# Reworked prologue of a fused attention and FFN kernel: eight-deep input buffering, normalisation on ScalarE, and per-column-group rotary work for the first head pair

A Trainium2 kernel in raw Bass for eight cores, reviewed for correctness before it was run.

## The reference

~~~python
import numpy as np
import jax
import jax.numpy as jnp
def _softmax(x, axis=-1):
    return jax.nn.softmax(x, axis=axis)
def _gelu(x):
    return jax.nn.gelu(x, approximate=True)
def _silu(x):
    return jax.nn.silu(x)
def _sigmoid(x):
    return jax.nn.sigmoid(x)
def _layernorm(x, axis=-1, eps=1e-5):
    m = jnp.mean(x, axis=axis, keepdims=True)
    v = jnp.var(x, axis=axis, keepdims=True)
    return (x - m) / jnp.sqrt(v + eps)
def _scatter_add(tgt, idx, src, axis=0):
    return tgt.at[idx].add(src)
def _segment_sum(src, seg, n):
    return jax.ops.segment_sum(src, seg, n)
kernel_name = 'mk_recurrent_d1_jaxref_1024_8ab2b6'
def setup_inputs(seed: int = 0):
    np.random.seed(seed)
    _w = jnp.asarray
    def _L0_attn_setup():
        import jax, jax.numpy as jnp
        import numpy as np
        D_MODEL = 1024
        NUM_HEADS = 16
        D_K = D_MODEL // NUM_HEADS
        ROPE_THETA = 10000.0
        def _apply_rope(t):
            S, dk = (t.shape[-2], t.shape[-1])
            inv_freq = 1.0 / ROPE_THETA ** (jnp.arange(0, dk, 2) / dk)
            angles = jnp.outer(jnp.arange(S), inv_freq)
            cos = jnp.repeat(jnp.cos(angles), 2, axis=-1).astype(t.dtype)
            sin = jnp.repeat(jnp.sin(angles), 2, axis=-1).astype(t.dtype)
            t_even = t[..., 0::2]
            t_odd = t[..., 1::2]
            t_rot = jnp.stack([-t_odd, t_even], axis=-1).reshape(t.shape)
            return t * cos + t_rot * sin
        key = jax.random.key(seed)
        kx, kq, kk, kv, ko = jax.random.split(key, 5)
        B, S = (4, 2048)
        std = (2.0 / (D_MODEL + D_MODEL)) ** 0.5
        def w(k):
            return jax.random.truncated_normal(k, -3.0, 3.0, (D_MODEL, D_MODEL), jnp.float32) * std
        return {'x': jax.random.normal(kx, (B, S, D_MODEL), jnp.float32), 'Wq': w(kq), 'Wk': w(kk), 'Wv': w(kv), 'Wo': w(ko)}
    _L0_attn_in = _L0_attn_setup()
    def _L0_ffn_setup():
        import jax, jax.numpy as jnp
        import numpy as np
        B, S, H, F, G = (8, 2048, 1024, 4096, 128)
        EPS = 1e-05
        def _dequant(q, scales, g):
            K, N = q.shape
            w = (q.astype(jnp.float32) - 128.0).reshape(K // g, g, N) * scales[:, None, :]
            return w.reshape(K, N)
        key = jax.random.key(seed)
        ks = jax.random.split(key, 8)
        x = jax.random.normal(ks[0], (B, S, H), dtype=jnp.float32)
        ln_gamma = jnp.ones((H,), jnp.float32)
        ln_beta = jnp.zeros((H,), jnp.float32)
        fc1_q = jax.random.randint(ks[1], (H, F), 0, 256, dtype=jnp.int32)
        fc2_q = jax.random.randint(ks[2], (F, H), 0, 256, dtype=jnp.int32)
        fc1_scales = jax.random.uniform(ks[3], (H // G, F), jnp.float32) * 0.02 + 0.001
        fc2_scales = jax.random.uniform(ks[4], (F // G, H), jnp.float32) * 0.02 + 0.001
        fc1_bias = jax.random.normal(ks[5], (F,), jnp.float32) * 0.02
        fc2_bias = jax.random.normal(ks[6], (H,), jnp.float32) * 0.02
        return {'x': x, 'ln_gamma': ln_gamma, 'ln_beta': ln_beta, 'fc1_q': fc1_q, 'fc1_scales': fc1_scales, 'fc1_bias': fc1_bias, 'fc2_q': fc2_q, 'fc2_scales': fc2_scales, 'fc2_bias': fc2_bias}
    _L0_ffn_in = _L0_ffn_setup()
    _d = {
        "L0_attn_x": _L0_attn_in["x"],
        "L0_attn_Wq": _L0_attn_in["Wq"],
        "L0_attn_Wk": _L0_attn_in["Wk"],
        "L0_attn_Wv": _L0_attn_in["Wv"],
        "L0_attn_Wo": _L0_attn_in["Wo"],
        "L0_ffn_ln_gamma": _L0_ffn_in["ln_gamma"],
        "L0_ffn_ln_beta": _L0_ffn_in["ln_beta"],
        "L0_ffn_fc1_q": _L0_ffn_in["fc1_q"],
        "L0_ffn_fc1_scales": _L0_ffn_in["fc1_scales"],
        "L0_ffn_fc1_bias": _L0_ffn_in["fc1_bias"],
        "L0_ffn_fc2_q": _L0_ffn_in["fc2_q"],
        "L0_ffn_fc2_scales": _L0_ffn_in["fc2_scales"],
        "L0_ffn_fc2_bias": _L0_ffn_in["fc2_bias"],
    }
    _x0 = _d["L0_attn_x"]
    _d["L0_attn_x"] = jax.random.normal(jax.random.fold_in(jax.random.key(seed), 1), (8, 2048, 1024), dtype=_x0.dtype)
    del _x0
    return _d
def reference(L0_attn_x, L0_attn_Wq, L0_attn_Wk, L0_attn_Wv, L0_attn_Wo, L0_ffn_ln_gamma, L0_ffn_ln_beta, L0_ffn_fc1_q, L0_ffn_fc1_scales, L0_ffn_fc1_bias, L0_ffn_fc2_q, L0_ffn_fc2_scales, L0_ffn_fc2_bias):
    def _L0_attn_ref(x, Wq, Wk, Wv, Wo):
        import jax, jax.numpy as jnp
        import numpy as np
        D_MODEL = 1024
        NUM_HEADS = 16
        D_K = D_MODEL // NUM_HEADS
        ROPE_THETA = 10000.0
        def _apply_rope(t):
            S, dk = (t.shape[-2], t.shape[-1])
            inv_freq = 1.0 / ROPE_THETA ** (jnp.arange(0, dk, 2) / dk)
            angles = jnp.outer(jnp.arange(S), inv_freq)
            cos = jnp.repeat(jnp.cos(angles), 2, axis=-1).astype(t.dtype)
            sin = jnp.repeat(jnp.sin(angles), 2, axis=-1).astype(t.dtype)
            t_even = t[..., 0::2]
            t_odd = t[..., 1::2]
            t_rot = jnp.stack([-t_odd, t_even], axis=-1).reshape(t.shape)
            return t * cos + t_rot * sin
        B, S, D = x.shape
        H, dk = (NUM_HEADS, D_K)
        q = jnp.einsum('bsi,io->bso', x, Wq).reshape(B, S, H, dk).swapaxes(1, 2)
        k = jnp.einsum('bsi,io->bso', x, Wk).reshape(B, S, H, dk).swapaxes(1, 2)
        v = jnp.einsum('bsi,io->bso', x, Wv).reshape(B, S, H, dk).swapaxes(1, 2)
        q = _apply_rope(q)
        k = _apply_rope(k)
        scores = jnp.einsum('bhqd,bhkd->bhqk', q, k) / dk ** 0.5
        causal = jnp.tril(jnp.ones((S, S), dtype=bool))
        scores = jnp.where(causal, scores, -jnp.inf)
        attn = jax.nn.softmax(scores, axis=-1)
        out = jnp.einsum('bhqk,bhkd->bhqd', attn, v)
        out = out.swapaxes(1, 2).reshape(B, S, D)
        return jnp.einsum('bsi,io->bso', out, Wo)
    def _L0_ffn_ref(x, ln_gamma, ln_beta, fc1_q, fc1_scales, fc1_bias, fc2_q, fc2_scales, fc2_bias):
        import jax, jax.numpy as jnp
        import numpy as np
        B, S, H, F, G = (8, 2048, 1024, 4096, 128)
        EPS = 1e-05
        def _dequant(q, scales, g):
            K, N = q.shape
            w = (q.astype(jnp.float32) - 128.0).reshape(K // g, g, N) * scales[:, None, :]
            return w.reshape(K, N)
        residual = x
        mu = jnp.mean(x, axis=-1, keepdims=True)
        var = jnp.mean(jnp.square(x - mu), axis=-1, keepdims=True)
        h = (x - mu) * jax.lax.rsqrt(var + EPS) * ln_gamma + ln_beta
        hf = h.reshape(-1, H)
        w1 = _dequant(fc1_q, fc1_scales, G)
        y = hf @ w1 + fc1_bias
        y = jax.nn.silu(y)
        w2 = _dequant(fc2_q, fc2_scales, G)
        z = y @ w2 + fc2_bias
        return residual + 0.5 * z.reshape(residual.shape)
    x = L0_attn_x
    xn = _layernorm(x, axis=-1)
    s = _L0_attn_ref(xn, L0_attn_Wq, L0_attn_Wk, L0_attn_Wv, L0_attn_Wo)
    g = _silu(_L0_ffn_ref(xn, L0_ffn_ln_gamma, L0_ffn_ln_beta, L0_ffn_fc1_q, L0_ffn_fc1_scales, L0_ffn_fc1_bias, L0_ffn_fc2_q, L0_ffn_fc2_scales, L0_ffn_fc2_bias))
    x = x + s * g
    return x
~~~

## The kernel before

This version passed the check below.

Parts that the change does not touch are left out, as marked.

~~~python
import numpy as np
import ml_dtypes
from contextlib import ExitStack
import concourse.bass as bass
import concourse.mybir as mybir
from concourse.bass_utils import run_bass_kernel_spmd
F32 = mybir.dt.float32
BF16 = mybir.dt.bfloat16
I32 = mybir.dt.int32
AF = mybir.ActivationFunctionType
ALU = mybir.AluOpType
AX = mybir.AxisListType
S = 2048
D = 1024
H = 16
DK = 64
F = 4096
NT = S // 128
NCH = D // 128
NFC = F // 128
NP = H // 2
EPS = 1e-5
LN8 = float(np.log(0.125))
BASE = 16896
TOP = 229344
class Eng:
    def __init__(self, sem):
# ... lines 28 to 30 left out
        self.seen = {}
    def do(self, fn):
        self.items.append(fn)
    def tick(self, fn):
        self.n += 1
        self.items.append(lambda e: fn(e).then_inc(self.sem, 1))
        return (self.sem, self.n)
    def wait(self, *toks):
        for tok in toks:
            if tok is None:
# ... lines 41 to 44 left out
            self.seen[sem.num] = v
            self.items.append(lambda e, sem=sem, v=v: e.wait_ge(sem, v))
    def dma(self, slot, out, in_):
        slot.n += 16
        self.items.append(lambda e: e.dma_start(out=out, in_=in_).then_inc(slot.sem, 16))
        return (slot.sem, slot.n)
class Slot:
    def __init__(self, sem):
        self.sem = sem
        self.n = 0
def fap(t, dims, offset=0):
    return bass.AP(t, offset, [[t.shape[1], 128]] + [list(d) for d in dims])
def build_nc():
    nc = bass.Bass("TRN2", target_bir_lowering=False)
    nc.sbuf_base = TOP
    x_d = nc.dram_tensor("x", [S, D], F32, kind="ExternalInput")
    wq_d = nc.dram_tensor("wq", [NP * 128, D], F32, kind="ExternalInput")
    wk_d = nc.dram_tensor("wk", [NP * 128, D], F32, kind="ExternalInput")
    wv_d = nc.dram_tensor("wv", [D, D], F32, kind="ExternalInput")
    wo_d = nc.dram_tensor("wo", [D, D], F32, kind="ExternalInput")
    gam_d = nc.dram_tensor("ln_gamma", [128, NCH], F32, kind="ExternalInput")
    bet_d = nc.dram_tensor("ln_beta", [128, NCH], F32, kind="ExternalInput")
    q1_d = nc.dram_tensor("fc1_q", [NFC * 128, D], I32, kind="ExternalInput")
    s1_d = nc.dram_tensor("fc1_scales", [NFC, D], F32, kind="ExternalInput")
    b1_d = nc.dram_tensor("fc1_bias", [128, NFC], F32, kind="ExternalInput")
    q2_d = nc.dram_tensor("fc2_q", [F, D], I32, kind="ExternalInput")
    s2_d = nc.dram_tensor("fc2_scales", [NFC, D], F32, kind="ExternalInput")
    b2_d = nc.dram_tensor("fc2_bias", [D], F32, kind="ExternalInput")
    ths_d = nc.dram_tensor("ths", [128, S], F32, kind="ExternalInput")
    thc_d = nc.dram_tensor("thc", [128, S], F32, kind="ExternalInput")
    idn_d = nc.dram_tensor("ident", [128, 128], F32, kind="ExternalInput")
    msk_d = nc.dram_tensor("cmask", [128, 128], F32, kind="ExternalInput")
    out_d = nc.dram_tensor("out", [S, D], F32, kind="ExternalOutput")
    y_d = nc.dram_tensor("y_spill", [8 * 128, NFC * 256], BF16, kind="Internal")
    w1_d = nc.dram_tensor("w1_deq", [NFC * 128, D], BF16, kind="Internal")
    w2_d = nc.dram_tensor("w2_deq", [F, D], BF16, kind="Internal")
    g2_d = nc.dram_tensor("g2_row", [16, 128], F32, kind="Internal")
    def at(name, cols, dt, off):
        return nc.alloc_sbuf_tensor_at(name, [128, cols], dt, offset=off).ap().tensor
    pos = [BASE]
    def const(name, cols, dt, size):
        off = pos[0]
        pos[0] += (cols * size + 31) // 32 * 32
        return at(name, cols, dt, off)
    gam = const("gam", NCH, F32, 4)
    bet = const("bet", NCH, F32, 4)
    b1 = const("b1", NFC, F32, 4)
    b2h = const("b2h", D, F32, 4)
    idn = const("idn", 128, BF16, 2)
    idn_f = const("idn_f", 128, F32, 4)
    msk = const("msk", 128, BF16, 2)
    ones64 = const("ones64", 64, BF16, 2)
    hsel = const("hsel", 32, BF16, 2)
    ones_row = const("ones_row", 128, BF16, 2)
    mv = const("mv", 2 * NT, F32, 4)
    bst = const("bst", 24, F32, 4)
    r1 = const("r1", NT, F32, 4)
    lnv = const("lnv", NT, F32, 4)
    g2t = const("g2t", NT, F32, 4)
    g2b = const("g2b", 128, F32, 4)
    eps = const("eps", 1, F32, 4)
    ln8 = const("ln8", 1, F32, 4)
    nm = const("nm", 2, F32, 4)
    nm2 = const("nm2", 4, F32, 4)
    stb = const("stb", 2, BF16, 2)
    negub = const("negub", NP, F32, 4)
    def region(size):
        off = pos[0]
# ... lines 113 to 115 left out
    RA, RB, RC = region(32768), region(32768), region(32768)
    RD = region(16384)
    RE = region(20480)
    RF = region(12288)
    RG = region(18432)
    RH = region(8192)
    RI = region(8192)
    RK = region(20480)
    xn = at("xn", NCH * S, BF16, RA)
    v_tm = at("v_tm", NT * D, BF16, RB)
    o_fm = at("o_fm", NP * S, BF16, RC)
    qb = [[at(f"qk{i}{j}", S, BF16, RD + 8192 * i + 4096 * j) for j in range(2)] for i in range(2)]
    raw = [at(f"raw{j}", S, BF16, RE + 4096 * j) for j in range(2)]
    swp = [at(f"swp{j}", S, BF16, RE + 8192 + 4096 * j) for j in range(2)]
    sq = at("sq", S, BF16, RE + 16384)
    pbuf = [at(f"pb{i}", 1024, BF16, RF + 2048 * i) for i in range(6)]
    linv = [at(f"linv{i}", 512, F32, RG + 2048 * i) for i in range(2)]
    wqk = [[at(f"wqk{i}{j}", 1024, BF16, RH + 4096 * i + 2048 * j) for j in range(2)] for i in range(2)]
    cos_t = at("cos_t", S, BF16, RI)
    sin_t = at("sin_t", S, BF16, RI + 4096)
    dq_at = [(RK, RK + 8192, RK + 16384), (RK + 4096, RK + 12288, RK + 18432), (RG + 4096, RG + 8192, RG + 12288)]
    dqi = [at(f"dqi{i}", 1024, I32, dq_at[i][0]) for i in range(3)]
    dqs = [at(f"dqs{i}", 1024, F32, dq_at[i][1]) for i in range(3)]
    dqo = [at(f"dqo{i}", 1024, BF16, dq_at[i][2]) for i in range(3)]
    xbuf = [at(f"xbuf{i}", D, F32, RK + 4096 * i) for i in range(4)]
    xnb = [at(f"xnb{i}", D, BF16, RK + 16384 + 2048 * i) for i in range(2)]
    wv = [at(f"wv{p}", NCH * 256, BF16, RC + 4096 * (4 + p)) for p in range(4)]
    ths = at("ths_sb", S, F32, RG)
    thc = at("thc_sb", S, F32, RG + 8192)
    g2_rep = at("g2_rep", S, BF16, RI)
    w2a = at("w2a", 16 * D, BF16, RB)
    w2b = at("w2b", 16 * D, BF16, RD)
    w1t = [at(f"w1t{i}", D, BF16, RH + 2048 * i) for i in range(4)]
    yst = [at(f"yst{i}", S, BF16, RF + 4096 * i) for i in range(3)]
    wo = at("wo_sb", NCH * D, BF16, RG)
    ybuf = [at("ybuf0", NFC * 256, BF16, RK), at("ybuf1", NFC * 256, BF16, RA),
            at("ybuf2", NFC * 256, BF16, RA + 16384)]
    xt = [at(f"xt{i}", D, F32, RI + 4096 * i) for i in range(2)]
    tf = [at(f"tf{i}", D, F32, RF + 4096 * i) for i in range(2)]
    with ExitStack() as es:
        def sem(name):
            return es.enter_context(nc.semaphore(name))
        PE, VE, SC, GP, SP = (Eng(sem(n)) for n in ("cPE", "cVE", "cSC", "cGP", "cSP"))
        def slot(name):
            return Slot(sem(name))
        ps = [es.enter_context(nc.psum_tensor(f"ps{i}", [128, 1024], F32)) for i in range(4)]
        fb = [ps[3][:, 0:512], ps[3][:, 512:1024]]
        sl_c, sl_cp, sl_cm = slot("sC"), slot("sCP"), slot("sCM")
        sl_x = [slot(f"sX{i}") for i in range(4)]
        sl_th = slot("sTH")
        sl_wv = [slot(f"sWV{i}") for i in range(4)]
        sl_w = [slot(f"sW{i}") for i in range(2)]
        sl_sw = [slot(f"sSW{i}") for i in range(2)]
        sl_dl = [slot(f"sDL{i}") for i in range(3)]
        sl_ds = [slot(f"sDS{i}") for i in range(3)]
        sl_g, sl_gr = slot("sG"), slot("sGR")
        sl_w1 = [slot(f"sW1{i}") for i in range(4)]
        sl_w2 = slot("sW2")
        sl_wo = slot("sWO")
        sl_ys = [slot(f"sYS{i}") for i in range(3)]
        sl_y = [slot(f"sY{i}") for i in range(3)]
        sl_xt = [slot(f"sXT{i}") for i in range(2)]
        sl_o = [slot(f"sO{i}") for i in range(2)]
        now = [0]
        put_off = []
        heavy = [False]
        def later(n, fn):
            put_off.append((now[0] + n, fn))
        def step():
            now[0] += 1
            heavy[0] = False
# ... lines 187 to 198 left out
        GP.do(lambda e: e.memset(ln8[:], LN8))
        t_eps = GP.tick(lambda e: e.memset(eps[:], EPS))
        GP.wait(t_eps)
        GP.do(lambda e: e.memset(hsel[0:64, 0:1], 1.0))
        t_gp0 = GP.tick(lambda e: e.memset(hsel[64:128, 1:2], 1.0))
        def load_wqk(m, wait=None):
            GP.wait(wait)
            GP.dma(sl_w[m % 2], wqk[m % 2][0][:], wq_d[128 * m:128 * (m + 1), :])
            return GP.dma(sl_w[m % 2], wqk[m % 2][1][:], wk_d[128 * m:128 * (m + 1), :])
        t_wqk = {0: load_wqk(0)}
        t_x = {0: (sl_x[0].sem, 16)}
        t_xn, t_T, t_ev, t_ag, t_r1 = {}, {}, {}, {}, {}
        def load_x(t):
            if t >= 4:
                SP.wait(t_xn[t - 4])
            t_x[t] = SP.dma(sl_x[t % 4], xbuf[t % 4][:], x_d[128 * t:128 * (t + 1), :])
        def stats(t):
            xb = xbuf[t % 4]
            o = 12 * (t % 2)
            VE.wait(t_x[t])
            VE.do(lambda e: e.bn_stats(bst[:, o:o + 6], xb[:, 0:512]))
            tok = VE.tick(lambda e: e.bn_stats(bst[:, o + 6:o + 12], xb[:, 512:1024]))
            VE.wait(tok)
            t_ag[t] = VE.tick(lambda e: e.bn_aggr(mv[:, 2 * t:2 * t + 2], bst[:, o:o + 12]))
            SC.wait(t_ag[t], t_eps)
            tok = SC.tick(lambda e: e.activation(lnv[:, t:t + 1], mv[:, 2 * t + 1:2 * t + 2], AF.Ln,
                                                 bias=eps[:, 0:1]))
            SC.wait(tok)
            t_r1[t] = SC.tick(lambda e: e.activation(r1[:, t:t + 1], lnv[:, t:t + 1], AF.Exp, scale=-0.5))
        def norm(t):
            xb, xo = xbuf[t % 4], xnb[t % 2]
            VE.wait(t_r1[t], t_T.get(t - 2))
            t_xn[t] = VE.tick(lambda e: e.tensor_scalar(
                xo[:], xb[:], mv[:, 2 * t:2 * t + 1], r1[:, t:t + 1], ALU.subtract, ALU.mult))
        def transp(t):
            xo = xnb[t % 2]
            pt = fb[t % 2].bitcast(BF16)
            PE.wait(t_xn[t], t_idn, t_ev.get(t - 2))
            for fc in range(NCH):
                fn = (lambda fc: lambda e: e.transpose(
                    pt[:, 128 * fc:128 * (fc + 1)], xo[:, 128 * fc:128 * (fc + 1)], idn[:]))(fc)
                if fc < NCH - 1:
                    PE.do(fn)
                else:
                    t_T[t] = PE.tick(fn)
            SC.wait(t_T[t])
            t_ev[t] = SC.tick(lambda e: e.activation(
                fap(xn, [[S, NCH], [1, 128]], offset=128 * t),
                pt.rearrange("p (a b) -> p a b", b=128), AF.Copy))
        f_free = {0: None, 1: None}
        f_next = [0]
        t_raw, t_sq, t_nq, t_swap, t_rope = {}, {}, {}, {}, {}
        t_sqf = [None]
        t_last_s = {}
        t_unit = {}
        t_wv, t_v, t_vmm = {}, {}, {}
        t_nm, t_neg, t_row, t_stb, t_trn = {}, {}, {}, {}, {}
        def take_bank():
            b = f_next[0] % 2
            f_next[0] += 1
            PE.wait(f_free[b])
            return b
        def side_bank():
            b = f_next[0] % 2
            PE.wait(f_free[b])
            return b
        def unit(m, j, tg, bank=None, free=None):
            state = {}
            def one(fc):
                if fc == 0:
# ... lines 269 to 271 left out
                    else:
                        PE.wait(free)
                        state["p"] = bank
                    PE.wait(t_wqk[m], t_ev[4 * tg + 3])
                p = state["p"]
                w = wqk[m % 2][j]
# ... lines 278 to 280 left out
                if fc < NCH - 1:
                    PE.do(fn)
                    return
                tok = PE.tick(fn)
                t_unit[(m, j, tg)] = tok
                VE.wait(tok, t_rope.get((m - 1, j)))
                t_raw[(m, j, tg)] = VE.tick(lambda e: e.tensor_copy(raw[j][:, 512 * tg:512 * (tg + 1)], p))
                if bank is None:
                    f_free[state["b"]] = t_raw[(m, j, tg)]
                if tg == 3:
                    swap(m, j)
                    square(m, j)
                    later(5, lambda: rope(m, j))
                    if j == 1 and m + 2 < NP:
                        t_wqk[m + 2] = load_wqk(m + 2, tok)
            return [(1.0, (lambda fc: lambda: one(fc))(fc)) for fc in range(NCH)]
        def load_wv(p):
            t_wv[p] = GP.dma(sl_wv[p], fap(wv[p], [[256, NCH], [1, 256]]),
                             bass.AP(wv_d, 256 * p, [[D, 128], [128 * D, NCH], [1, 256]]))
        def v_unit(p, t2, bank=None, free=None):
            state = {}
            def one(u, fc):
                t = 2 * t2 + u
                if (u, fc) == (0, 0):
                    if bank is None:
                        state["b"] = take_bank()
                        state["p"] = fb[state["b"]]
                    else:
                        PE.wait(free)
                        state["p"] = bank
                    PE.wait(t_wv[p], t_ev[2 * t2 + 1])
                z = state["p"]
                fn = (lambda e: e.matmul(
                    z[:, 256 * u:256 * (u + 1)], xn[:, S * fc + 128 * t:S * fc + 128 * (t + 1)],
                    wv[p][:, 256 * fc:256 * (fc + 1)], start=(fc == 0), stop=(fc == NCH - 1)))
                if (u, fc) != (1, NCH - 1):
                    PE.do(fn)
                    return
                tok = PE.tick(fn)
                t_vmm[p] = tok
                VE.wait(tok)
                t_v[(p, t2)] = VE.tick(lambda e: e.tensor_copy(
                    fap(v_tm, [[D, 2], [1, 256]], offset=2 * D * t2 + 256 * p),
                    z.rearrange("p (a b) -> p a b", b=256)))
                if bank is None:
                    f_free[state["b"]] = t_v[(p, t2)]
            return [(0.5, (lambda u, fc: lambda: one(u, fc))(u, fc)) for u in range(2) for fc in range(NCH)]
        def swap(m, j):
            SP.wait(t_raw[(m, j, 3)], t_rope.get((m - 1, j)))
            for a, b in ((0, 32), (32, 0), (64, 96), (96, 64)):
                t_swap[(m, j)] = SP.dma(sl_sw[j], swp[j][a:a + 32, :], raw[j][b:b + 32, :])
        def square(m, j):
            VE.wait(t_raw[(m, j, 3)], t_sqf[0])
            t_sq[(m, j)] = VE.tick(lambda e: e.tensor_mul(sq[:], raw[j][:], raw[j][:]))
        def norm_mm(m, j):
            b = side_bank()
            PE.wait(t_sq[(m, j)], t_gp0)
            for tg in range(4):
                fn = (lambda tg: lambda e: e.matmul(
                    ps[3][32 * tg:32 * (tg + 1), 512 * b:512 * (b + 1)], hsel[:],
                    sq[:, 512 * tg:512 * (tg + 1)], start=True, stop=True,
                    tile_position=(0, 32 * tg), skip_group_check=True))(tg)
                if tg < 3:
                    PE.do(fn)
                else:
                    tok = PE.tick(fn)
            t_sqf[0] = tok
            VE.wait(tok)
            if j == 0:
                VE.wait(t_trn.get(m - 1))
            t_nm[(m, j)] = VE.tick(lambda e: e.reduce_max(nm[:, j:j + 1], fb[b], axis=AX.X))
            f_free[b] = t_nm[(m, j)]
        def bound_rows(m):
            b = side_bank()
            PE.wait(t_nm[(m, 0)], t_nm[(m, 1)], t_c)
            PE.do(lambda e: e.transpose(ps[3][0:1, 512 * b:512 * b + 128], nm[:, 0:1], idn_f[:]))
            tok = PE.tick(lambda e: e.transpose(ps[3][0:1, 512 * b + 128:512 * b + 256], nm[:, 1:2], idn_f[:]))
            t_trn[m] = tok
            VE.wait(tok)
# ... lines 360 to 363 left out
            tok = VE.tick(lambda e: e.tensor_scalar(
                nm2[0:1, 2:3], nm2[0:1, 0:1], nm2[0:1, 1:2], 1e-18, ALU.mult, ALU.max))
            SC.wait(tok, t_gp0)
            tok = SC.tick(lambda e: e.activation(nm2[0:1, 3:4], nm2[0:1, 2:3], AF.Ln))
            SC.wait(tok)
            tok = SC.tick(lambda e: e.activation(nm2[0:1, 2:3], nm2[0:1, 3:4], AF.Exp, scale=0.5,
                                                 bias=ln8[0:1, 0:1]))
            VE.wait(tok)
            t_stb[m] = VE.tick(lambda e: e.tensor_scalar(
                stb[0:1, 0:1], nm2[0:1, 2:3], 1.0, -1.0, ALU.add, ALU.mult))
        def bound_bc(m):
            b = side_bank()
            PE.wait(t_stb[m])
            tok = PE.tick(lambda e: e.matmul(fb[b][:, 0:1], ones_row[0:1, :], stb[0:1, 0:1], start=True, stop=True))
            VE.wait(tok)
            t_neg[m] = VE.tick(lambda e: e.tensor_copy(negub[:, m:m + 1], fb[b][:, 0:1]))
            f_free[b] = t_neg[m]
        def rope(m, j):
            def by_sin():
                heavy[0] = True
                VE.wait(t_swap[(m, j)], t_cos)
                VE.do(lambda e: e.tensor_mul(swp[j][:], swp[j][:], sin_t[:]))
            def by_cos():
                heavy[0] = True
                tok = VE.tick(lambda e: e.tensor_mul(raw[j][:], raw[j][:], cos_t[:]))
                later(max(1, 9 + 20 * (m - 1) - now[0]), lambda: add(tok))
            def add(tok):
                heavy[0] = True
                VE.wait(tok, t_last_s.get(m - 2))
                t_rope[(m, j)] = VE.tick(lambda e: e.tensor_add(qb[m % 2][j][:], raw[j][:], swp[j][:]))
            by_sin()
            later(1, by_cos)
        for t in range(1, 4):
            load_x(t)
        load_c = [(idn_f, idn_d[:]), (gam, gam_d[:]), (bet, bet_d[:]), (b1, b1_d[:]),
                  (b2h, bass.AP(b2_d, 0, [[0, 128], [1, D]]))]
        t_cos = None
        stats(0)
        for t in range(NT):
            if t + 1 < NT:
                stats(t + 1)
            norm(t)
            if t + 4 < NT:
                load_x(t + 4)
            transp(t)
            if t == 2:
                GP.wait(t_x[3])
                load_wv(0)
            if t == 11:
                for dst, src in load_c:
                    t_c = SP.dma(sl_c, dst[:], src)
                SP.dma(sl_th, thc[:], thc_d[:])
                t_th = SP.dma(sl_th, ths[:], ths_d[:])
            if t % 4 == 3:
                tg = t // 4
                def first_qk(j):
                    for _, fn in unit(0, j, tg, bank=ps[2][:, 512 * j:512 * (j + 1)], free=t_raw.get((0, j, tg - 1))):
                        fn()
                first_qk(0)
                for k in range(2):
                    t2 = 2 * tg + k
                    for _, fn in v_unit(0, t2, bank=ps[k][:, 0:512], free=t_v.get((0, t2 - 2))):
                        fn()
                if tg == 3:
                    for b in range(2):
                        f_free[b] = t_ev[NT - 2 + b]
                    norm_mm(0, 0)
                first_qk(1)
        t_g2t = [None]
        def g2_chain():
            VE.wait(t_c, t_r1[NT - 1])
            tok = VE.tick(lambda e: e.tensor_mul(g2t[:], r1[:], r1[:]))
            VE.wait(tok)
            tok = VE.tick(lambda e: e.tensor_mul(g2t[:], g2t[:], fap(mv, [[2, NT]], offset=1)))
            SC.wait(tok)
            tok = SC.tick(lambda e: e.activation(lnv[:], g2t[:], AF.Ln, bias=eps[:, 0:1]))
            SC.wait(tok)
            tok = SC.tick(lambda e: e.activation(g2t[:], lnv[:], AF.Exp, scale=-0.5))
            t_g2t[0] = tok
            VE.do(lambda e: e.tensor_scalar_mul(b2h[:], b2h[:], 0.5))
        def g2_row():
            b = side_bank()
            PE.wait(t_g2t[0], t_c)
            tok = PE.tick(lambda e: e.transpose(ps[3][0:16, 512 * b:512 * b + 128], g2t[:, 0:16], idn_f[:]))
            VE.wait(tok)
            tok = VE.tick(lambda e: e.tensor_copy(g2b[0:16, :], ps[3][0:16, 512 * b:512 * b + 128]))
            f_free[b] = tok
            SP.wait(tok)
            t_row[0] = SP.dma(sl_g, g2_d[:], g2b[0:16, :])
        g2_chain()
        SC.wait(t_th)
        SC.do(lambda e: e.activation(cos_t[:], thc[:], AF.Sin))
        t_cos = SC.tick(lambda e: e.activation(sin_t[:], ths[:], AF.Sin))
        GP.wait(t_x[NT - 1])
        load_wv(1)
        t_wqk[1] = load_wqk(1)
        for p in range(2, 4):
            load_wv(p)
        order = [("v", 1, range(0, 2)), ("q", 1, None), ("q", 2, None), ("v", 1, range(2, 8)), ("q", 3, None), ("q", 4, None),
                 ("v", 2, range(8)), ("q", 5, None), ("q", 6, None), ("v", 3, range(8)), ("q", 7, None)]
        extra = [(4.0, (1.0, lambda: norm_mm(0, 1))),
                 (9.0, (0.2, lambda: bound_rows(0))), (17.0, (0.1, lambda: bound_bc(0))),
                 (26.0, (0.1, lambda: g2_row()))]
        units = []
        at_pos = 0.0
        for what, m, part in order:
            if what == "q":
                extra.append((at_pos + 38, (1.0, (lambda m: lambda: norm_mm(m, 0))(m))))
                extra.append((at_pos + 70, (1.0, (lambda m: lambda: norm_mm(m, 1))(m))))
                extra.append((at_pos + 76, (0.2, (lambda m: lambda: bound_rows(m))(m))))
                extra.append((at_pos + 84, (0.1, (lambda m: lambda: bound_bc(m))(m))))
                for j in range(2):
                    for tg in range(4):
                        units += unit(m, j, tg)
            else:
                for t2 in part:
                    units += v_unit(m, t2)
# ... lines 481 to 483 left out
        while units or extra:
            if extra and (extra[0][0] <= at_pos or not units):
                if extra[0][0] > at_pos:
                    fill.append((1.0, lambda: None))
                    at_pos += 1.0
                else:
                    fill.append(extra.pop(0)[1])
            else:
                fill.append(units.pop(0))
                at_pos += fill[-1][0]
        filled = [0.0]
        def fill_to(target):
            while fill and filled[0] + 0.5 * fill[0][0] <= target:
                cost, fn = fill.pop(0)
                filled[0] += cost
                fn()
        total = sum(c for c, _ in fill)
        lead = 33.0
        fill_to(15.0)
        for _ in range(8):
            step()
        fill_to(lead)
        jobs = [(0, c) for c in range(NFC)] + [(1, c) for c in range(NFC)]
        n_att = 48
        t_dl, t_dv, t_ds = {}, {}, {}
        on_set = {}
        t_free0 = [t_xn[NT - 1], t_T[NT - 1], t_T[NT - 2], t_cos]
        def dq_set(k):
            return k % 3 if k < n_att else k % 2
        def dq_load(k):
            w, c = jobs[k]
            qd, sd = ((q1_d, s1_d), (q2_d, s2_d))[w]
# ... lines 516 to 523 left out
        t_dso = {}
        def dq_do(k, dst=None):
            i = dq_set(k)
            out = dqo[i][:] if dst is None else dst
            VE.wait(t_dl[k], *t_free0)
            if dst is None:
                VE.wait(t_dso.get(i))
            t_dv[k] = VE.tick(lambda e: e.scalar_tensor_tensor(
                out, dqi[i][:], -128.0, dqs[i][:], ALU.add, ALU.mult))
# ... lines 533 to 545 left out
        t_s, t_p, t_pfree = {}, {}, {}
        t_bank = [None, None]
        at_next = []
        t_o = {}
        slot_of = {}
        used = [0]
        t_exp_bank = {0: None, 1: None}
        def scores(m, qg, kt):
            half = kt % 2
            off = max(0, 128 * (kt - 4 * qg))
            n = 512 - off
            z = ps[half]
            qa, ka = qb[m % 2]
            PE.wait(t_rope[(m, 0)], t_rope[(m, 1)], t_exp_bank[half])
            if m == 0 and kt < 2:
                PE.wait(t_v[(0, 6)], t_v[(0, 7)])
            for jj in range(2):
                r = 64 * jj
                fn = (lambda jj, r: lambda e: e.matmul(
                    z[:, 512 * jj + off:512 * (jj + 1)], ka[r:r + 64, 128 * kt:128 * (kt + 1)],
                    qa[r:r + 64, 512 * qg + off:512 * (qg + 1)],
                    start=True, stop=True, tile_position=(r, 0)))(jj, r)
                if jj == 0:
                    PE.do(fn)
                else:
                    tok = PE.tick(fn)
            t_last_s[m] = tok
            return lambda: probs(m, qg, kt, tok)
        def probs(m, qg, kt, tok):
            half = kt % 2
            off = max(0, 128 * (kt - 4 * qg))
# ... lines 577 to 581 left out
            p = pbuf[u]
            SC.wait(tok, t_neg[m], t_pfree.get(u))
            tok = SC.tick(lambda e: e.activation(
                fap(p, [[512, 2], [1, n]], offset=off), fap(z, [[512, 2], [1, n]], offset=off),
                AF.Exp, bias=negub[:, m:m + 1], scale=0.125))
            t_exp_bank[half] = tok
            t_p[(m, qg, kt)] = tok
        def mask(m, qg, kt):
            off = 128 * (kt - 4 * qg)
            p = pbuf[slot_of[(m, qg, kt)]]
            VE.wait(t_p[(m, qg, kt)], t_msk)
            t_p[(m, qg, kt)] = VE.tick(lambda e: e.tensor_mul(
                fap(p, [[512, 2], [1, 128]], offset=off), fap(p, [[512, 2], [1, 128]], offset=off),
                fap(msk, [[0, 2], [1, 128]])))
        def values(m, qg, c):
            K = 4 * qg + 4
            PE.wait(t_v[(m // 2, c)])
            for what in range(2):
                for kt in (2 * c, 2 * c + 1):
                    off = max(0, 128 * (kt - 4 * qg))
                    p = pbuf[slot_of[(m, qg, kt)]]
                    PE.wait(t_p[(m, qg, kt)])
                    if kt == 0:
                        PE.wait(t_bank[what])
# ... lines 606 to 616 left out
            for kt in (2 * c, 2 * c + 1):
                t_pfree[slot_of[(m, qg, kt)]] = tok
            if 2 * c + 2 == K:
                group_end(m, qg, tok)
        def group_end(m, qg, tok):
            g = 4 * m + qg
            i = g % 2
            SC.wait(tok, t_o.get(g - 2))
            t_bank[1] = SC.tick(lambda e: e.activation(linv[i][:], ps[2][:, 512:1024], AF.Ln))
            SC.wait(t_bank[1])
            t_li = SC.tick(lambda e: e.activation(linv[i][:], linv[i][:], AF.Exp, scale=-1.0))
            def scale():
                VE.wait(t_li)
                if m >= 4:
                    VE.wait(t_vmm[m - 4])
                t_o[g] = VE.tick(lambda e: e.tensor_mul(
                    o_fm[:, S * m + 512 * qg:S * m + 512 * (qg + 1)], ps[2][:, 0:512], linv[i][:]))
                t_bank[0] = t_o[g]
            at_next.append(scale)
        kinds = []
        for m in range(NP):
            for qg in range(4):
                for c in range(2 * qg + 2):
                    w = 1.8 if c == 2 * qg + 1 else 3.0 if c == 2 * qg else 3.2
                    kinds.append((m, qg, c, w + (5.5 if c == 0 else 0.5 if c == 1 else 0.0)))
        last_fill = 20 * (NP - 1) - 7
        weight = sum(k[3] for k in kinds[:last_fill])
        t_h = {}
        t_g2 = [None]
        def load_g2():
            GP.wait(t_row[0], t_rope[(NP - 1, 1)])
            t_g2[0] = GP.dma(sl_gr, g2_rep[:], bass.AP(g2_d, 0, [[0, 128], [1, S]]))
        def make_h(fc):
            VE.wait(t_g2[0], t_c, t_unit[(NP - 1, 1, 3)])
            tok = VE.tick(lambda e: e.tensor_mul(xn[:, S * fc:S * (fc + 1)], xn[:, S * fc:S * (fc + 1)], g2_rep[:]))
            VE.wait(tok)
            t_h[fc] = VE.tick(lambda e: e.tensor_scalar(
                xn[:, S * fc:S * (fc + 1)], xn[:, S * fc:S * (fc + 1)], gam[:, fc:fc + 1], bet[:, fc:fc + 1],
                ALU.mult, ALU.add))
        t_w1, t_c1 = {}, {}
        def load_w1(f):
            if f < 4:
                SP.wait(t_unit[(NP - 1, 1, 3)])
            else:
                SP.wait(t_c1[f - 4])
            if f < 3:
                SP.wait(t_ds[NFC - 1], t_ds[NFC - 2], t_ds[NFC - 3])
            t_w1[f] = SP.dma(sl_w1[f % 4], w1t[f % 4][:], w1_d[128 * f:128 * (f + 1), :])
        for k in range(3):
            dq_load(k)
        done = 0
        run = 0.0
        prev = None
        ns = len(kinds)
        for s, (m, qg, c, w) in enumerate(kinds):
            step()
            for fn in at_next:
                fn()
            at_next.clear()
            if prev and prev[2] >= 2 * prev[1]:
                for kt in (2 * prev[2], 2 * prev[2] + 1):
                    mask(prev[0], prev[1], kt)
            if done < n_att and (n_att * (s + 1)) // (ns - 8) > done and (
                    not heavy[0] or (n_att * (s + 1)) // (ns - 8) > done + 1):
                dq_next(done)
                done += 1
            exps = [scores(m, qg, kt) for kt in (2 * c, 2 * c + 1)]
            exps[0]()
            if c == 0 and prev:
                values(*prev)
            exps[1]()
            if s < last_fill:
                run += w
                fill_to(lead + (total - lead) * run / weight)
            else:
                fill_to(1e9)
            if c > 0:
# ... lines 694 to 721 left out
        for f in range(NFC):
            if f + 3 < NFC:
                load_w1(f + 3)
            if f == 0:
                GP.wait(t_o[31], t_ds[n_att - 1], t_ds[n_att - 2], t_ds[n_att - 3])
                SP.wait(t_att, t_ds[n_att - 1], t_ds[n_att - 2], t_ds[n_att - 3])
                VE.wait(t_att)
                for k in range(n_att, n_att + 2):
                    dq_load(k)
            if 18 <= f < 26:
                GP.wait(t_c1[f - 2])
                t_wo = GP.dma(sl_wo, wo[:, 1024 * (f - 18):1024 * (f - 17)], wo_d[128 * (f - 18):128 * (f - 17), :])
            if f < 16:
# ... lines 735 to 741 left out
            for tg in range(4):
# ... lines 743 to 746 left out
                elif n_ring <= 4:
                    PE.wait(t_exp_bank[k // 2])
                for fc in range(NCH):
                    if f == 0 and tg == 0:
# ... lines 751 to 757 left out
                    else:
                        tok = PE.tick(fn)
                SC.wait(tok, t_ys.get(f - 3), t_c)
                if f < 3:
                    SC.wait(t_att)
                t_ring[k] = SC.tick((lambda k, f, tg: lambda e: e.activation(
                    yst[f % 3][:, 512 * tg:512 * (tg + 1)], ring[k], AF.Silu, bias=b1[:, f:f + 1]))(k, f, tg))
# ... lines 765 to 780 left out
        def load_xt(t):
            SP.wait(t_fin.get(t - 2), t_h[NCH - 1])
            t_xt[t] = SP.dma(sl_xt[t % 2], xt[t % 2][:], x_d[128 * t:128 * (t + 1), :])
        def out_proj(t):
            z = ps[2 - 2 * (t % 2)]
            PE.wait(t_wo, t_o[31], t_s_free.get(t - 2), t_bank[0], t_bank[1], t_ring[2], t_ring[3], t_ring[0], t_ring[1])
            for hf in range(2):
                for fc in range(NCH):
# ... lines 789 to 796 left out
        def fc2(t):
            g, i = t // 2, (t // 2) % 3
            z = ps[3 - 2 * (t % 2)]
            sp = ps[2 - 2 * (t % 2)]
            PE.wait(t_y[g], t_w2, t_dv[len(jobs) - 1], t_z_free.get(t - 2), f_free[0], f_free[1])
            u = t % 2
            xx, ff = xt[u], tf[u]
            VE.wait(t_xt[t], t_o_out.get(t - 2), t_ys[NFC - 1], t_ys[NFC - 2], t_ys[NFC - 3])
            tok = VE.tick(lambda e: e.tensor_scalar(ff[:], xx[:], mv[:, 2 * t:2 * t + 1], r1[:, t:t + 1],
                                                    ALU.subtract, ALU.mult))
            VE.wait(tok)
            t_tf = VE.tick(lambda e: e.tensor_add(ff[:], ff[:], b2h[:]))
            for hf in range(2):
# ... lines 810 to 825 left out
                t_z_free[t] = tok
                SC.wait(tok)
                t_g = SC.tick((lambda lo, hi: lambda e: e.activation(ff[:, lo:hi], ff[:, lo:hi], AF.Silu))(lo, hi))
                VE.wait(t_g, t_sd[t])
# ... lines 830 to 843 left out
        for t in range(NT):
# ... lines 845 to 849 left out
            if t % 2 == 1 and t // 2 + 3 < 8:
                load_y(t // 2 + 3)
        SP.wait(t_o_out[NT - 2], t_o_out[NT - 1])
        with nc.Block("main_block") as blk:
            blk.sync(lambda e: [f(e) for f in SP.items])
# ... lines 855 to 859 left out
_CONST_CACHE = {}
def _constants():
# ... lines 862 to 870 left out
    _CONST_CACHE.update(
        ths=np.concatenate([-s, s, -s, s], axis=0),
        thc=np.tile(wrap(ang + np.pi / 2), (4, 1)),
# ... lines 874 to 908 left out
~~~

## The change

The change shortens the time before attention starts. Input tiles go through eight buffers instead of four, and normalisation moves from VectorE to ScalarE as `Identity(x * r1 + nb)`. The first head pair's projection, half-swap, squaring and rotary step are done per 512-column group, mostly inside the tile loop. The swap, squares and last rotary group are spread so that scores for a query group start once its own columns are ready, and the weight loads and fill schedule are shifted to match.

~~~diff
--- before.py
+++ after.py
@@ -99,8 +99,9 @@
     mv = const("mv", 2 * NT, F32, 4)
     bst = const("bst", 24, F32, 4)
     r1 = const("r1", NT, F32, 4)
     lnv = const("lnv", NT, F32, 4)
+    nb = const("nb", NT, F32, 4)
     g2t = const("g2t", NT, F32, 4)
     g2b = const("g2b", 128, F32, 4)
     eps = const("eps", 1, F32, 4)
     ln8 = const("ln8", 1, F32, 4)
@@ -136,9 +137,11 @@
     dq_at = [(RK, RK + 8192, RK + 16384), (RK + 4096, RK + 12288, RK + 18432), (RG + 4096, RG + 8192, RG + 12288)]
     dqi = [at(f"dqi{i}", 1024, I32, dq_at[i][0]) for i in range(3)]
     dqs = [at(f"dqs{i}", 1024, F32, dq_at[i][1]) for i in range(3)]
     dqo = [at(f"dqo{i}", 1024, BF16, dq_at[i][2]) for i in range(3)]
-    xbuf = [at(f"xbuf{i}", D, F32, RK + 4096 * i) for i in range(4)]
+    xbuf = ([at(f"xbuf{i}", D, F32, RK + 4096 * i) for i in range(4)]
+            + [at(f"xbuf{i + 4}", D, F32, RC + 4096 * i) for i in range(4)])
+    sqb = at("sqb", S, BF16, RF)
     xnb = [at(f"xnb{i}", D, BF16, RK + 16384 + 2048 * i) for i in range(2)]
     wv = [at(f"wv{p}", NCH * 256, BF16, RC + 4096 * (4 + p)) for p in range(4)]
     ths = at("ths_sb", S, F32, RG)
     thc = at("thc_sb", S, F32, RG + 8192)
@@ -160,9 +163,10 @@
             return Slot(sem(name))
         ps = [es.enter_context(nc.psum_tensor(f"ps{i}", [128, 1024], F32)) for i in range(4)]
         fb = [ps[3][:, 0:512], ps[3][:, 512:1024]]
         sl_c, sl_cp, sl_cm = slot("sC"), slot("sCP"), slot("sCM")
-        sl_x = [slot(f"sX{i}") for i in range(4)]
+        sl_x = [slot(f"sX{i}") for i in range(8)]
+        sl_s0 = [slot(f"sS0{i}") for i in range(4)]
         sl_th = slot("sTH")
         sl_wv = [slot(f"sWV{i}") for i in range(4)]
         sl_w = [slot(f"sW{i}") for i in range(2)]
         sl_sw = [slot(f"sSW{i}") for i in range(2)]
@@ -208,13 +212,13 @@
         t_wqk = {0: load_wqk(0)}
         t_x = {0: (sl_x[0].sem, 16)}
         t_xn, t_T, t_ev, t_ag, t_r1 = {}, {}, {}, {}, {}
         def load_x(t):
-            if t >= 4:
-                SP.wait(t_xn[t - 4])
-            t_x[t] = SP.dma(sl_x[t % 4], xbuf[t % 4][:], x_d[128 * t:128 * (t + 1), :])
+            if t >= 8:
+                SP.wait(t_xn[t - 8])
+            t_x[t] = SP.dma(sl_x[t % 8], xbuf[t % 8][:], x_d[128 * t:128 * (t + 1), :])
         def stats(t):
-            xb = xbuf[t % 4]
+            xb = xbuf[t % 8]
             o = 12 * (t % 2)
             VE.wait(t_x[t])
             VE.do(lambda e: e.bn_stats(bst[:, o:o + 6], xb[:, 0:512]))
             tok = VE.tick(lambda e: e.bn_stats(bst[:, o + 6:o + 12], xb[:, 512:1024]))
@@ -225,12 +229,15 @@
                                                  bias=eps[:, 0:1]))
             SC.wait(tok)
             t_r1[t] = SC.tick(lambda e: e.activation(r1[:, t:t + 1], lnv[:, t:t + 1], AF.Exp, scale=-0.5))
         def norm(t):
-            xb, xo = xbuf[t % 4], xnb[t % 2]
-            VE.wait(t_r1[t], t_T.get(t - 2))
-            t_xn[t] = VE.tick(lambda e: e.tensor_scalar(
-                xo[:], xb[:], mv[:, 2 * t:2 * t + 1], r1[:, t:t + 1], ALU.subtract, ALU.mult))
+            xb, xo = xbuf[t % 8], xnb[t % 2]
+            VE.wait(t_r1[t])
+            tok = VE.tick(lambda e: e.tensor_scalar(
+                nb[:, t:t + 1], mv[:, 2 * t:2 * t + 1], r1[:, t:t + 1], -1.0, ALU.mult, ALU.mult))
+            SC.wait(tok, t_T.get(t - 2))
+            t_xn[t] = SC.tick(lambda e: e.activation(
+                xo[:], xb[:], AF.Identity, bias=nb[:, t:t + 1], scale=r1[:, t:t + 1]))
         def transp(t):
             xo = xnb[t % 2]
             pt = fb[t % 2].bitcast(BF16)
             PE.wait(t_xn[t], t_idn, t_ev.get(t - 2))
@@ -240,8 +247,10 @@
                 if fc < NCH - 1:
                     PE.do(fn)
                 else:
                     t_T[t] = PE.tick(fn)
+        def to_xn(t):
+            pt = fb[t % 2].bitcast(BF16)
             SC.wait(t_T[t])
             t_ev[t] = SC.tick(lambda e: e.activation(
                 fap(xn, [[S, NCH], [1, 128]], offset=128 * t),
                 pt.rearrange("p (a b) -> p a b", b=128), AF.Copy))
@@ -289,16 +298,16 @@
                     f_free[state["b"]] = t_raw[(m, j, tg)]
                 if tg == 3:
                     swap(m, j)
                     square(m, j)
-                    later(5, lambda: rope(m, j))
+                    later(3 if m == 1 else 5, lambda: rope(m, j))
                     if j == 1 and m + 2 < NP:
                         t_wqk[m + 2] = load_wqk(m + 2, tok)
             return [(1.0, (lambda fc: lambda: one(fc))(fc)) for fc in range(NCH)]
         def load_wv(p):
             t_wv[p] = GP.dma(sl_wv[p], fap(wv[p], [[256, NCH], [1, 256]]),
                              bass.AP(wv_d, 256 * p, [[D, 128], [128 * D, NCH], [1, 256]]))
-        def v_unit(p, t2, bank=None, free=None):
+        def v_unit(p, t2, bank=None, free=None, put=None):
             state = {}
             def one(u, fc):
                 t = 2 * t2 + u
                 if (u, fc) == (0, 0):
@@ -317,14 +326,19 @@
                     PE.do(fn)
                     return
                 tok = PE.tick(fn)
                 t_vmm[p] = tok
-                VE.wait(tok)
-                t_v[(p, t2)] = VE.tick(lambda e: e.tensor_copy(
-                    fap(v_tm, [[D, 2], [1, 256]], offset=2 * D * t2 + 256 * p),
-                    z.rearrange("p (a b) -> p a b", b=256)))
-                if bank is None:
-                    f_free[state["b"]] = t_v[(p, t2)]
+                def out():
+                    VE.wait(tok)
+                    t_v[(p, t2)] = VE.tick(lambda e: e.tensor_copy(
+                        fap(v_tm, [[D, 2], [1, 256]], offset=2 * D * t2 + 256 * p),
+                        z.rearrange("p (a b) -> p a b", b=256)))
+                    if bank is None:
+                        f_free[state["b"]] = t_v[(p, t2)]
+                if put is None:
+                    out()
+                else:
+                    put(out)
             return [(0.5, (lambda u, fc: lambda: one(u, fc))(u, fc)) for u in range(2) for fc in range(NCH)]
         def swap(m, j):
             SP.wait(t_raw[(m, j, 3)], t_rope.get((m - 1, j)))
             for a, b in ((0, 32), (32, 0), (64, 96), (96, 64)):
@@ -333,19 +347,21 @@
             VE.wait(t_raw[(m, j, 3)], t_sqf[0])
             t_sq[(m, j)] = VE.tick(lambda e: e.tensor_mul(sq[:], raw[j][:], raw[j][:]))
         def norm_mm(m, j):
             b = side_bank()
+            src = sqb if (m, j) == (0, 1) else sq
             PE.wait(t_sq[(m, j)], t_gp0)
             for tg in range(4):
                 fn = (lambda tg: lambda e: e.matmul(
                     ps[3][32 * tg:32 * (tg + 1), 512 * b:512 * (b + 1)], hsel[:],
-                    sq[:, 512 * tg:512 * (tg + 1)], start=True, stop=True,
+                    src[:, 512 * tg:512 * (tg + 1)], start=True, stop=True,
                     tile_position=(0, 32 * tg), skip_group_check=True))(tg)
                 if tg < 3:
                     PE.do(fn)
                 else:
                     tok = PE.tick(fn)
-            t_sqf[0] = tok
+            if src is sq:
+                t_sqf[0] = tok
             VE.wait(tok)
             if j == 0:
                 VE.wait(t_trn.get(m - 1))
             t_nm[(m, j)] = VE.tick(lambda e: e.reduce_max(nm[:, j:j + 1], fb[b], axis=AX.X))
@@ -385,51 +401,115 @@
                 VE.do(lambda e: e.tensor_mul(swp[j][:], swp[j][:], sin_t[:]))
             def by_cos():
                 heavy[0] = True
                 tok = VE.tick(lambda e: e.tensor_mul(raw[j][:], raw[j][:], cos_t[:]))
-                later(max(1, 9 + 20 * (m - 1) - now[0]), lambda: add(tok))
+                later(max(1, 1 + 20 * (m - 1) - now[0]), lambda: add(tok))
             def add(tok):
                 heavy[0] = True
                 VE.wait(tok, t_last_s.get(m - 2))
                 t_rope[(m, j)] = VE.tick(lambda e: e.tensor_add(qb[m % 2][j][:], raw[j][:], swp[j][:]))
             by_sin()
             later(1, by_cos)
-        for t in range(1, 4):
+        load_wv(0)
+        for t in range(1, 8):
             load_x(t)
         load_c = [(idn_f, idn_d[:]), (gam, gam_d[:]), (bet, bet_d[:]), (b1, b1_d[:]),
                   (b2h, bass.AP(b2_d, 0, [[0, 128], [1, D]]))]
         t_cos = None
-        stats(0)
-        for t in range(NT):
-            if t + 1 < NT:
-                stats(t + 1)
-            norm(t)
-            if t + 4 < NT:
-                load_x(t + 4)
-            transp(t)
-            if t == 2:
-                GP.wait(t_x[3])
-                load_wv(0)
-            if t == 11:
+        t_c = None
+        t_s0 = {}
+        def qk0(j, tg):
+            p = ps[2][:, 512 * j:512 * (j + 1)]
+            PE.wait(t_wqk[0], t_ev[4 * tg + 3], t_raw.get((0, j, tg - 1)))
+            for fc in range(NCH):
+                fn = (lambda fc: lambda e: e.matmul(
+                    p, wqk[0][j][:, 128 * fc:128 * (fc + 1)], xn[:, S * fc + 512 * tg:S * fc + 512 * (tg + 1)],
+                    start=(fc == 0), stop=(fc == NCH - 1)))(fc)
+                if fc < NCH - 1:
+                    PE.do(fn)
+                else:
+                    tok = PE.tick(fn)
+            t_unit[(0, j, tg)] = tok
+        def raw0(j, tg):
+            VE.wait(t_unit[(0, j, tg)])
+            t_raw[(0, j, tg)] = VE.tick(lambda e: e.tensor_copy(
+                raw[j][:, 512 * tg:512 * (tg + 1)], ps[2][:, 512 * j:512 * (j + 1)]))
+            SP.wait(t_raw[(0, j, tg)])
+            for a, b in ((0, 32), (32, 0), (64, 96), (96, 64)):
+                t_s0[tg] = SP.dma(sl_s0[tg], swp[j][a:a + 32, 512 * tg:512 * (tg + 1)],
+                                  raw[j][b:b + 32, 512 * tg:512 * (tg + 1)])
+        t_rope0 = {}
+        def square0(tg):
+            lo, hi = 512 * tg, 512 * (tg + 1)
+            for j in range(2):
+                dst = (sq, sqb)[j]
+                VE.wait(t_raw[(0, j, tg)])
+                t_sq[(0, j)] = VE.tick((lambda j, dst: lambda e: e.tensor_mul(
+                    dst[:, lo:hi], raw[j][:, lo:hi], raw[j][:, lo:hi]))(j, dst))
+        def rope0(tg):
+            lo, hi = 512 * tg, 512 * (tg + 1)
+            VE.wait(t_s0[tg], t_cos)
+            toks = []
+            for j in range(2):
+                VE.do((lambda j: lambda e: e.tensor_mul(swp[j][:, lo:hi], swp[j][:, lo:hi], sin_t[:, lo:hi]))(j))
+                toks.append(VE.tick((lambda j: lambda e: e.tensor_mul(
+                    raw[j][:, lo:hi], raw[j][:, lo:hi], cos_t[:, lo:hi]))(j)))
+            for j in range(2):
+                VE.wait(toks[j])
+                t_rope[(0, j)] = VE.tick((lambda j: lambda e: e.tensor_add(
+                    qb[0][j][:, lo:hi], raw[j][:, lo:hi], swp[j][:, lo:hi]))(j))
+            t_rope0[tg] = t_rope[(0, 1)]
+        def v0(t2, put):
+            for _, fn in v_unit(0, t2, bank=ps[t2 % 2][:, 0:512], free=t_v.get((0, t2 - 2)), put=put):
+                fn()
+        for t in range(NT + 2):
+            if t < NT:
+                stats(t)
+            if 1 <= t <= NT:
+                norm(t - 1)
+                transp(t - 1)
+            if 8 <= t + 6 < NT:
+                load_x(t + 6)
+            if t >= 2:
+                to_xn(t - 2)
+            if t == 5:
+                SP.dma(sl_th, thc[:], thc_d[:])
+                t_th = SP.dma(sl_th, ths[:], ths_d[:])
+            if t == 12:
+                GP.wait(t_x[12])
+                load_wv(1)
+                t_wqk[1] = load_wqk(1)
+            if t == 10:
                 for dst, src in load_c:
                     t_c = SP.dma(sl_c, dst[:], src)
-                SP.dma(sl_th, thc[:], thc_d[:])
-                t_th = SP.dma(sl_th, ths[:], ths_d[:])
-            if t % 4 == 3:
-                tg = t // 4
-                def first_qk(j):
-                    for _, fn in unit(0, j, tg, bank=ps[2][:, 512 * j:512 * (j + 1)], free=t_raw.get((0, j, tg - 1))):
-                        fn()
-                first_qk(0)
-                for k in range(2):
-                    t2 = 2 * tg + k
-                    for _, fn in v_unit(0, t2, bank=ps[k][:, 0:512], free=t_v.get((0, t2 - 2))):
-                        fn()
-                if tg == 3:
-                    for b in range(2):
-                        f_free[b] = t_ev[NT - 2 + b]
-                    norm_mm(0, 0)
-                first_qk(1)
+            if t == 11:
+                SC.wait(t_th)
+                SC.do(lambda e: e.activation(cos_t[:], thc[:], AF.Sin))
+                t_cos = SC.tick(lambda e: e.activation(sin_t[:], ths[:], AF.Sin))
+            tg, k = divmod(t - 5, 4)
+            if 0 <= tg < 3:
+                if k < 2:
+                    qk0(k, tg)
+                    later(2, (lambda k, tg: lambda: raw0(k, tg))(k, tg))
+                else:
+                    v0(2 * tg + k - 2, lambda out: later(2, out))
+                if k == 3:
+                    later(3, (lambda tg: lambda: square0(tg))(tg))
+                    later(3 if tg > 0 else 5, (lambda tg: lambda: rope0(tg))(tg))
+            step()
+        while put_off:
+            step()
+        for j in range(2):
+            qk0(j, 3)
+        for k in range(2):
+            v0(6 + k, lambda out: later(1, out))
+        for j in range(2):
+            raw0(j, 3)
+        square0(3)
+        step()
+        for b in range(2):
+            f_free[b] = t_ev[NT - 2 + b]
+        now[0] = 0
         t_g2t = [None]
         def g2_chain():
             VE.wait(t_c, t_r1[NT - 1])
             tok = VE.tick(lambda e: e.tensor_mul(g2t[:], r1[:], r1[:]))
@@ -450,21 +530,13 @@
             f_free[b] = tok
             SP.wait(tok)
             t_row[0] = SP.dma(sl_g, g2_d[:], g2b[0:16, :])
         g2_chain()
-        SC.wait(t_th)
-        SC.do(lambda e: e.activation(cos_t[:], thc[:], AF.Sin))
-        t_cos = SC.tick(lambda e: e.activation(sin_t[:], ths[:], AF.Sin))
-        GP.wait(t_x[NT - 1])
-        load_wv(1)
-        t_wqk[1] = load_wqk(1)
-        for p in range(2, 4):
-            load_wv(p)
-        order = [("v", 1, range(0, 2)), ("q", 1, None), ("q", 2, None), ("v", 1, range(2, 8)), ("q", 3, None), ("q", 4, None),
+        order = [("v", 1, range(0, 4)), ("q", 1, None), ("q", 2, None), ("v", 1, range(4, 8)), ("q", 3, None), ("q", 4, None),
                  ("v", 2, range(8)), ("q", 5, None), ("q", 6, None), ("v", 3, range(8)), ("q", 7, None)]
-        extra = [(4.0, (1.0, lambda: norm_mm(0, 1))),
-                 (9.0, (0.2, lambda: bound_rows(0))), (17.0, (0.1, lambda: bound_bc(0))),
-                 (26.0, (0.1, lambda: g2_row()))]
+        extra = [(0.0, (1.0, lambda: norm_mm(0, 0))), (4.0, (1.0, lambda: norm_mm(0, 1))),
+                 (9.0, (0.2, lambda: bound_rows(0))), (20.0, (0.1, lambda: bound_bc(0))),
+                 (44.0, (0.1, lambda: g2_row()))]
         units = []
         at_pos = 0.0
         for what, m, part in order:
             if what == "q":
@@ -497,12 +569,9 @@
                 cost, fn = fill.pop(0)
                 filled[0] += cost
                 fn()
         total = sum(c for c, _ in fill)
-        lead = 33.0
-        fill_to(15.0)
-        for _ in range(8):
-            step()
+        lead = 24.0
         fill_to(lead)
         jobs = [(0, c) for c in range(NFC)] + [(1, c) for c in range(NFC)]
         n_att = 48
         t_dl, t_dv, t_ds = {}, {}, {}
@@ -555,9 +624,13 @@
             off = max(0, 128 * (kt - 4 * qg))
             n = 512 - off
             z = ps[half]
             qa, ka = qb[m % 2]
-            PE.wait(t_rope[(m, 0)], t_rope[(m, 1)], t_exp_bank[half])
+            if m == 0:
+                PE.wait(t_rope0[qg])
+            else:
+                PE.wait(t_rope[(m, 0)], t_rope[(m, 1)])
+            PE.wait(t_exp_bank[half])
             if m == 0 and kt < 2:
                 PE.wait(t_v[(0, 6)], t_v[(0, 7)])
             for jj in range(2):
                 r = 64 * jj
@@ -626,8 +699,9 @@
             SC.wait(t_bank[1])
             t_li = SC.tick(lambda e: e.activation(linv[i][:], linv[i][:], AF.Exp, scale=-1.0))
             def scale():
                 VE.wait(t_li)
+                VE.wait(t_xn[NT - 1])
                 if m >= 4:
                     VE.wait(t_vmm[m - 4])
                 t_o[g] = VE.tick(lambda e: e.tensor_mul(
                     o_fm[:, S * m + 512 * qg:S * m + 512 * (qg + 1)], ps[2][:, 0:512], linv[i][:]))
@@ -661,23 +735,31 @@
                 SP.wait(t_c1[f - 4])
             if f < 3:
                 SP.wait(t_ds[NFC - 1], t_ds[NFC - 2], t_ds[NFC - 3])
             t_w1[f] = SP.dma(sl_w1[f % 4], w1t[f % 4][:], w1_d[128 * f:128 * (f + 1), :])
-        for k in range(3):
-            dq_load(k)
         done = 0
         run = 0.0
         prev = None
         ns = len(kinds)
         for s, (m, qg, c, w) in enumerate(kinds):
             step()
+            if s == 1:
+                rope0(3)
+                for k in range(3):
+                    dq_load(k)
+            if s in (3, 5, 7):
+                GP.wait(t_last_s[0])
+                if s == 3:
+                    t_wqk[2] = load_wqk(2, t_unit[(0, 1, 3)])
+                else:
+                    load_wv(2 if s == 5 else 3)
             for fn in at_next:
                 fn()
             at_next.clear()
             if prev and prev[2] >= 2 * prev[1]:
                 for kt in (2 * prev[2], 2 * prev[2] + 1):
                     mask(prev[0], prev[1], kt)
-            if done < n_att and (n_att * (s + 1)) // (ns - 8) > done and (
+            if s > 3 and done < n_att and (n_att * (s + 1)) // (ns - 8) > done and (
                     not heavy[0] or (n_att * (s + 1)) // (ns - 8) > done + 1):
                 dq_next(done)
                 done += 1
             exps = [scores(m, qg, kt) for kt in (2 * c, 2 * c + 1)]
~~~

## The check

The check is the build for the chip, then a run in the instruction-level simulator with its race detector on. The run must end, and the outputs must be finite and agree with the reference within bounds. The ways it can end:

A. it passes
B. a data race: two accesses to the same memory (SBUF, PSUM or DRAM) that nothing orders, a PSUM bank conflict among them
C. a semaphore race: a wait that different increments can meet, or an increment or clear that is not ordered with a wait and can change what the wait sees
D. deadlock or hang: instructions wait on each other for ever, whether the build finds the cycle, the simulator stops, or the run times out
E. NaN or inf turns up in an output or on the way
F. wrong values: finite, but they differ from the reference by more than the check allows
G. a read of memory that was never written or still holds another tile's data, or an access out of bounds
H. the build refuses the kernel: no space, an operand or instruction that the hardware rules do not allow, or a check of the builder such as low-precision accumulation
I. the chip stops the program with an error

## The review, before the run

**Deadlock.** Except for `t_x[0]`, every token comes from an item already emitted, and each engine runs in emission order. Nothing can wait on later work. The remaining build risk is a missing key, or a `.get` that silently returns None.

**SBUF space.** The constants come to 6944 bytes with `nb`, and the regions to 202752. From `BASE` this ends at 226592, below `TOP` 229344.

**xbuf4..7 on RC.** They occupy the `o_fm` bytes of m = 0..3; `wv` starts at RC+16384. `scale` waits `t_xn[NT - 1]`, a ScalarE token that follows every read of x. Reloads wait `t_xn[t - 8]`.

**sqb on RF.** It shares bytes with `pbuf[0]` and `pbuf[1]`. The first `probs` waits `t_neg[0]`. That follows `bound_bc(0)`, `bound_rows(0)`, `t_nm[(0, 1)]` and the matmuls that read `sqb`.

**norm on ScalarE.** `tok` follows VectorE's waits on `t_x[t]` and `t_r1[t]`, so x, `r1` and `nb` are all ordered. `xnb` reuse waits `t_T[t-2]`. The sign is right: `nb = mean * r1 * -1`. The Trainium skill's ScalarE page allows per-partition pointers for both scale and bias.

**Transpose banks.** `transp(t-1)` needs `t_ev[t-3]`, emitted one trip earlier. `qk0` at t = 5, 9, 13 needs `t_ev[3]`, `[7]`, `[11]`, each emitted in that same trip just before it.

**ps[2] handover.** `t_bank` starts as None, and of the rotary tokens the first scores wait only on `t_rope0[0]`. The wait on `t_v[(0, 6)], t_v[(0, 7)]` closes the gap, because those VectorE copies are emitted after `raw0(j, 3)`. The same wait guards `ps[0]` and `ps[1]`.

**Swap semaphores.** Each `sl_s0[tg]` receives eight increments of 16, and its only wait is for 128. `sl_x` reuse follows the earlier wait. `sl_w[0]` is reused after `t_unit[(0, 1, 3)]`.

**rope0.** `t_cos` is emitted at t = 11; `rope0(0)` comes out at the end of t = 12. Scores of group qg read columns below 512(qg+1), which `t_rope0[qg]` covers.

**Schedule.** Total fill is 678.5 and weight is 549.9, so the rate is 1.190 per unit of `run`.
- `fill_to(24)` reaches `bound_bc(0)` at 22.2, so `t_neg[0]` exists.
- `unit(1,0,0)` copies into `raw` at s = 2, after `rope0(3)` at s = 1. Its `.get` therefore returns the final token.
- `unit(1,1,3)` ends at s = 13. With `later(3)` the add is emitted at s = 18, before s = 20.
- `bound_bc(1)` needs 120.65; the target at s = 19 is 121.1. It is tight but in time.
- `add(3,0)` is at s = 48 and the overwriting `unit(4,0,0)` at s = 49. `add(5,0)` is at 89 and `unit(6,0,0)` at 90.
- `add` for m starts at now = 1+20(m-1), which is s = 20(m-1), after the last score of m-2.
- `t_wqk[2]` appears at s = 3, long before q2. `wv` 2 and 3 also arrive early.
- Dequantisation starts at s = 4 and still finishes 48 jobs.

**sq reuse.** `norm_mm(0,1)` reads `sqb` and leaves `t_sqf` alone. `square(1,0)` therefore waits on `norm_mm(0,0)`, the only reader of `sq`.

**Side banks.** `f_free` is seeded with `t_ev[14]` and `t_ev[15]`. The extras at 4, 9 and 20 each use the bank not held by the open v unit; the one at 0 comes before any v unit.

**Late binding.** `raw0`, `square0`, `rope0`, `qk0` and the deferred `out` bind their indices through parameters or wrapped lambdas.

**Least trusted.** For tg = 1 and 2, `square0` and `rope0` fall due at the same step. `rope0` overwrites `raw` with no wait on `t_sq`. This is a write after a read on one in-order engine. The values it reads were already waited for through `t_raw`, and each add waits `toks[j]`. That should be safe unless the detector wants a semaphore even for this case. The second doubt is the thin margin for `bound_bc(1)`.

Chances: A 77%, B 10%, C 1%, D 1%, E 1%, F 4%, G 2%, H 3%, I 1%.

Forecast: A.

## The result

The version passed the check. It also gave the right result on a Trainium2 chip.

## Why

No earlier failing try is shown. The run settles that the version passes. The reasons below come from the code, and every slip named is not run.

**x tiles over `o_fm`.** `xbuf[4]` to `xbuf[7]` take RC to RC+16383, where `o_fm` holds pairs 0 to 3. `scale` has the new line `VE.wait(t_xn[NT - 1])`. That token is now ScalarE's, and ScalarE runs in order, so it follows every normalisation read. VectorE's `bn_stats` reads are covered too, through `t_ag`, `t_r1` and `nb`. `t_li`, waited for just before it, is a later ScalarE token, so that wait already covers these reads; the new line names the dependence but adds no ordering.

**In-place rotary work against the swap DMAs.** `raw0` starts four DMAs for each j, so `sl_s0[tg]` reaches 128. Both `raw0` calls of a group come before its `rope0`, so `VE.wait(t_s0[tg], t_cos)` waits for all eight. This covers the DMA reads of `raw` and the writes to `swp`. A `rope0` emitted between the two `raw0` calls would wait for only 64 and touch the k half too soon.

**Squares.** Both halves are now squared before either `norm_mm` runs, so q uses `sq` and k uses `sqb`. With one buffer the k squares would replace the q squares first. `sqb` lies on `pbuf[0]` and `pbuf[1]`. Their first write waits `t_neg[0]`, which depends on `norm_mm(0, 1)` through `t_nm[(0, 1)]`, `bound_rows` and `bound_bc`. The `src is sq` test is not needed for the order, because PE tokens are in order.

**qb reuse.** The emission step of each sum decides this. `now[0] = 0` precedes the attention loop, and `step()` at trip s makes it s+1. The sum for pair m is due at 1+20(m-1), which is s = 20(m-1), provided its multiplications are done by then. Pair m-2 has then emitted its last scores, so `t_last_s.get(m - 2)` is final. The old constant 9 matched eight `step()` calls that are now gone.

The prologue leaves the counter at 20: 18 trips, one draining step and one more. Without the reset the due time would already be past, and a sum whose cosine product came before s = 20(m-1) could be emitted one step after it; in this schedule no cosine product comes that early. `.get` would then return whatever score token existed, with no build error.

**PSUM handover.** `qk0` waits the previous `t_raw` on `ps[2]`. `v0` uses `t_v.get((0, t2 - 2))`: t2 = 0 is emitted at t = 7 with its copy due at 9, before t2 = 2 at t = 11. The first scores wait `t_v[(0, 6)], t_v[(0, 7)]`, whose copies follow `raw0(j, 3)` on VectorE. That frees `ps[0]`, `ps[1]` and `ps[2]`. Raising the copy's delay to five would make `.get` return None, and the matmul would no longer wait for the copy.

**Partial rotary readiness.** Scores of group qg read columns below 512(qg+1). VectorE tokens are in order, so `t_rope0[qg]` covers the earlier groups. `rope0(3)` comes at s = 1, and group 3 of pair 0 starts at s = 12, after 2+4+6 chunks.

**`square0` then `rope0`.** For tg = 1 and 2 both fall due at the same step. The overwrite of `raw` has no wait on `t_sq`. The pass shows only that the race detector did not report this pair; it does not show that a write after a read on one engine needs no wait.

**Numerics.** `x * r1 - mean * r1` replaces `(x - mean) * r1`. The input is unit normal, so the mean is small and little cancels. Inputs with a large mean were not run.

The evidence does not settle which of the other waits are strictly needed, nor whether the prologue became faster. The margin for `bound_bc(1)` rests on the fill arithmetic. Late, it would be a missing key when the kernel is built.

## On a chip

A simulator pass leaves open whether back-to-back work on one engine is visible in time on silicon: the Trainium skill's VectorE page reports stale reads there when no semaphore stands between the writer and the reader. The code waits with `VE.wait(toks[j])` before each rotary sum, and this version is reported to have given the right result on a Trainium2 chip. No timing is shown.

## The review in hindsight

The forecast was right. The deciding step was to turn the emission schedule into trip numbers: "`add` for m starts at now = 1+20(m-1), which is s = 20(m-1), after the last score of m-2". Since several waits use `.get`, only emission order shows whether they hold a real token, and the review worked that out for `raw` and `qb`. It also placed the bounds, whose plain keys would fail the build if late. The tests of `sqb` against `t_neg[0]` and of `xbuf` against `t_xn[NT - 1]` were also sound.

The place trusted least, `rope0` overwriting `raw` after `square0`, did no harm. The review's ground was a write after a read on one in-order engine; the pass does not confirm that ground.

One gap: it used the due step s = 20(m-1) without saying that it depends on `now[0] = 0` and on moving the constant from 9 to 1 when the eight lead steps were dropped. It also passed over the rounding change in the normalisation: of the arithmetic there it checked only the sign of `nb`.

## What to carry to other kernels

When a prologue is rescheduled in a kernel that builds its waits from tokens, count the emission step of each deferred action again. A `.get` that comes too early yields None or a stale token, and the build does not complain. When work moves to another engine, check that the tokens guarding buffer reuse still cover every reader, directly or through a chain. Where two results that shared one buffer in turn are now both produced before either is read, each needs its own buffer, and the first writer of the borrowed bytes must wait for the last reader.
